# A change to a kernel

A Trainium2 kernel in raw Bass. Each change is traced through the code before it is run; then its result is given, and at the end why.

## The inputs

From the reference program:

~~~python
kernel_name = 'mk_adaln_attn_ffn_d1_seqx_r8_5a3939'
~~~

The reference program's inputs, by name, type and shape:

~~~text
x: float32 [32, 32, 512]
itok_B_0_30: int32 [32]
itok_B_0_7: int32 [32]
L0_cond_weights: float32 [32, 32, 32]
L0_attn_wq: float32 [512, 512]
L0_attn_wk: float32 [512, 512]
L0_attn_wv: float32 [512, 512]
L0_attn_wo: float32 [512, 512]
L0_cond2_W: float32 [512, 512]
L0_cond2_Wr: float32 [8, 512]
L0_cond2_A: float32 [8, 16, 512]
L0_cond2_B: float32 [8, 512, 16]
L0_ffn_up: float32 [16, 32, 128]
L0_ffn_down: float32 [16, 128, 32]
L0_ffn_perm: int32 [512]
~~~

## The kernel

This version passes the check below. Parts that the changes do not touch are left out, as marked.

~~~python
from contextlib import ExitStack
import numpy as np
import concourse.bass as bass
from concourse import mybir
F32 = mybir.dt.float32
F32R = mybir.dt.float32r
I32 = mybir.dt.int32
U32 = mybir.dt.uint32
ALU = mybir.AluOpType
ACT = mybir.ActivationFunctionType
AX_X = mybir.AxisListType.X
P = 128
B, T, D = 32, 32, 512
NH, HD = 32, 16
E, R = 8, 16
FH, FD, FM = 16, 32, 128
LANG_BIAS, SCALING = 5.0, 2.0
KC = D // P
TILES = B * T // P
BT = P // T
GT = 2
G = TILES // GT
N = GT * P
HC = P // HD
XS = 3
# ... lines 26 to 29 left out
for _name, _n in [("ident", P), ("cos", T), ("sin", T), ("causal", T), ("head", HC), ("seq", BT),
                  ("row", KC), ("pos", 1), ("expert", E), ("expert16", E)]:
# ... lines 32 to 54 left out
def build(nc, x, subj, lang, wcond, wq, wk, wv, wo, w2, wr, wa, wb, up, down, perm, consts, out):
    ctx = ExitStack()
    with ctx:
        def sb(name, shape, dt=F32):
            return ctx.enter_context(nc.sbuf_tensor(name, shape, dt))
        def sem(name):
            return ctx.enter_context(nc.semaphore(name))
        WT = {n: sb(f"{n}T", [P, 2, KC, D], F32R) for n in ("wq", "wk", "wv", "wo", "w2")}
# ... lines 63 to 69 stand in the diff
        xs = sb("xs", [P, XS, GT, D])
        wg = sb("wg", [P, TILES, T])
        wbd = sb("wbd", [P, GT, BT, T])
        xc = sb("xc", [P, 2, KC, N], F32R)
        qr = sb("qr", [P, KC, N])
        kr = sb("kr", [P, KC, N])
        rot = sb("rot", [P, 2, N])
        kbd = sb("kbd", [P, KC, BT, HC * T])
        vz = sb("vz", [P, GT, NH // 2, 3 * HD])
        pr = sb("pr", [P, 5, NH // 2, T])
# ... lines 80 to 93 stand in the diff
        raw_r = raw_q[:, 2, :]
        raw_p = raw_q[:, 3, :].bitcast(I32)
        pick = y2[:, :, :, :].rearrange("p s c n -> p (s c n)").rearrange("p (c k) -> p c k", c=KC)
        raw_o = xs[:, 1:3, :, :].rearrange("p a t d -> p (a t) d")
        raw_w2 = raw_k
        bs = x1[:, :, 0:2, :].rearrange("p s a n -> p s (a n)")
        def attn_out(g):
# ... lines 101 to 107 stand in the diff
        hgf = act_flat[:, 3 * N:4 * N]
        _s = [0]
# ... lines 110 to 118 left out
        L, eq, cand, oh1, oh2 = (cut(GT, E) for _ in range(5))
        L2 = cut(GT, E)
        m1, m2, i1, e2, g1, g2 = (cut(GT) for _ in range(6))
        ids = sb("ids", [P, 2, B], I32)
# ... lines 123 to 164 stand in the diff
            if n % 2:
                wait_full(eng, S_scores(n // 8, n // 2 % 4))
            else:
                eng.wait_ge(scored, n // 2 + 1)
# ... lines 169 to 186 stand in the diff
        d_wq2 = sem("d_wq2")
        d_lora, d_up, d_dn, d_wg = sem("d_lora"), sem("d_up"), sem("d_dn"), [sem(f"d_wg{g}") for g in range(G)]
        d_out = [sem(f"d_out{g}") for g in range(G)]
        idx_ready = sem("idx_ready")
        setup = sem("setup")
# ... lines 192 to 198 stand in the diff
        kbd_v, kbd_p, scored = sem("kbd_v"), sem("kbd_p"), sem("scored")
        maxed, shifted, exped = sem("maxed"), sem("shifted"), sem("exped")
        summed, recip, normed, turned = sem("summed"), sem("recip"), sem("normed"), sem("turned")
        pbd_v, pbd_a, pv_done = sem("pbd_v"), sem("pbd_a"), sem("pv_done")
        o_hi = sem("o_hi")
        x1_hi = sem("x1_hi")
# ... lines 205 to 212 stand in the diff
        w_d = {"wq": wq, "wk": wk, "wv": wv, "wo": wo}
        block = ctx.enter_context(nc.Block())
        @block.sync
        def _(sp):
            def load_x(g):
                sp.dma_start(xs[:, g % XS, :, :], x_d[g]).then_inc(d_x[g], 16)
            def load_w(name, dst):
                sp.dma_start(dst, w_d[name].rearrange("(c p) k -> p c k", p=P)).then_inc(d_w[name], 16)
            sp.dma_start(cst[:, :], consts).then_inc(d_cst, 16)
            wq_rows = wq.rearrange("(c p) k -> p c k", p=P)
            for h, landed in ((slice(0, D // 2), d_w["wq"]), (slice(D // 2, D), d_wq2)):
                sp.dma_start(raw_q[:, :, h], wq_rows[:, :, h]).then_inc(landed, 16)
            load_x(0)
            with nc.allow_non_contiguous_dma(reason="512 indices, once"):
                sp.dma_start(permc[:, :], perm.rearrange("(c p) -> p c", p=P)).then_inc(d_permc, 16)
            sp.wait_ge(d_wg[0], 16 * GT)
# ... lines 229 to 231 left out
            wait_prep(sp, "wq")
            sp.dma_start(raw_a, wa.rearrange("e r d -> (e r) d")).then_inc(d_lora, 16)
            for c in range(KC):
                sp.dma_start(raw_b[:, c, :, :], wb[:, P * c:P * c + P, :].rearrange("e p r -> p e r")
                             ).then_inc(d_lora, 16)
# ... lines 237 to 243 stand in the diff
            load_x(1)
# ... lines 245 to 251 stand in the diff
                    sp.dma_start(out_d[g], xs[:, g % XS, :, :]).then_inc(d_out[g], 16)
                if g + XS < G:
                    sp.wait_ge(d_out[g], 16)
                    load_x(g + XS)
            for g in range(G):
                sp.wait_ge(d_out[g], 16 * GT if g == G - 1 else 16)
        @block.gpsimd
        def _(pool):
            pool.memset(vz[:, :, :, :], 0.0).then_inc(vz_zero, 1)
            pool.wait_ge(idx_ready, 1)
            for t in range(TILES):
                pool.indirect_dma_start(out=wg[:, t, :], out_offset=None,
                                        in_=wcond.rearrange("s c d -> (s c) d"),
                                        in_offset=bass.IndirectOffsetOnAxis(ap=idx[:, t:t + 1], axis=0)
                                        ).then_inc(d_wg[t // GT], 16)
            pool.wait_ge(d_permc, 16)
            wait_prep(pool, "wk")
            for c in range(KC):
                pool.indirect_dma_start(out=raw_w2[:, c, :], out_offset=None, in_=w2,
                                        in_offset=bass.IndirectOffsetOnAxis(
                                            ap=permc[:, c:c + 1].bitcast(U32), axis=0)
                                        ).then_inc(d_w["w2"], 16)
            def rope(g, i):
# ... lines 275 to 278 left out
                pool.tensor_tensor(rv, rv, con("sin").unsqueeze(1).to_broadcast([P, 2 * N // T, T]),
                                   ALU.mult).then_inc(rot_sin, 1)
                pool.wait_ge(rot_sin, n + 1)
                wait_read(pool, A(g, (Q, K_)[i // 2] + i % 2))
                pool.tensor_tensor(dst, dst, rv, ALU.add).then_inc(roped, 1)
            def k_blocks(g, t, c):
# ... lines 285 to 289 left out
                pool.tensor_tensor(
# ... lines 291 to 293 left out
                    ALU.mult).then_inc(kbd_p, 1)
            def shift(g, i):
                n = 4 * g + i
                pool.wait_ge(maxed, n + 1)
                pool.tensor_tensor(pr[:, i, :, :], pr[:, i, :, :],
                                   mx[:, i, :].unsqueeze(2).to_broadcast([P, NH // 2, T]),
                                   ALU.subtract).then_inc(shifted, 1)
# ... lines 301 to 333 left out
        def _(pe):
            def mm3(dst, hi_l, lo_l, hi_r, lo_r, start, stop, skip=False):
                pe.matmul(dst, hi_l, hi_r, start=start, stop=False, skip_group_check=skip)
                pe.matmul(dst, hi_l, lo_r, start=False, stop=False, skip_group_check=skip)
                return pe.matmul(dst, lo_l, hi_r, start=False, stop=stop, skip_group_check=skip)
            def prep_w(name, raw):
                pe.wait_ge(d_w[name], 64 if name == "w2" else 16)
                if name == "wq":
                    pe.wait_ge(d_cst, 16)
                for k in range(KC):
# ... lines 344 to 347 left out
                    for c in range(KC):
                        last = pe.transpose(bank(it)[:, P * c:P * c + P], raw[:, c, P * k:P * k + P], ident)
                    last.then_inc(s_full(it), 1)
            def cond(g, t):
# ... lines 352 to 355 left out
                for c in range(KC):
                    last = pe.matmul(bank(it)[:, P * c:P * c + P], xs[:, g % XS, t, P * c:P * c + P],
                                     wbd[:, t, :, :], start=True, stop=True)
                last.then_inc(s_full(it), 1)
            def qk(g, name, first, i):
                W = WT[name]
                if name == "wq" and i == 0:
                    for t in range(GT):
                        wait_read(pe, A(g, COND + t))
                it = A(g, first + i)
                wait_free(pe, it)
                for h in range(2):
                    c = 2 * i + h
                    for k in range(KC):
                        last = mm3(bank(it)[:, N * h:N * h + N],
                                   W[:, 0, k, P * c:P * c + P], W[:, 1, k, P * c:P * c + P],
                                   xc[:, 0, k, :], xc[:, 1, k, :], k == 0, k == KC - 1)
                last.then_inc(s_full(it), 1)
            def v(g, t):
                it = A(g, V + t)
                wait_free(pe, it)
                W = WT["wv"]
                for k in range(KC):
                    last = mm3(bank(it)[:, :], xc[:, 0, k, P * t:P * t + P], xc[:, 1, k, P * t:P * t + P],
                               W[:, 0, k, :], W[:, 1, k, :], k == 0, k == KC - 1)
                last.then_inc(s_full(it), 1)
            def scores(g, i):
# ... lines 383 to 386 left out
                for c in (2 * half, 2 * half + 1):
                    n = 8 * g + 4 * t + c
                    pe.wait_ge((kbd_v, kbd_p)[c % 2], n // 2 + 1)
                    for b in range(BT):
                        at = P * t + T * b
                        last = pe.matmul(bank(it)[T * b:T * b + T, N * (c % 2):N * (c % 2) + N],
# ... lines 393 to 399 stand in the diff
                n = 8 * g + 4 * t + c
                pe.wait_ge(pbd_v, n + 1)
                pe.wait_ge(pbd_a, n + 1)
                for e in range(2):
                    for j in range(4):
                        last = pe.matmul(bank(it)[32 * j:32 * j + 32, P * c:P * c + P],
                                         vz[:, t, 4 * c + j, HD * e:HD * e + 2 * HD],
                                         pbd[:, c % 2, 2 * j + e, :, :],
# ... lines 408 to 452 stand in the diff
                    last = pe.transpose(bank(it)[:, P * t:P * t + P],
# ... lines 454 to 460 stand in the diff
                for k in range(KC):
# ... lines 462 to 497 stand in the diff
                    wait_read(pe, S_down(g, i))
                    for c in (2 * i, 2 * i + 1):
                        for part in range(2):
                            last = pe.matmul(bank(it)[:, :], y2[:, part, c, P * t:P * t + P], unperm[:, c, :],
                                             start=(c == 0 and part == 0), stop=(c == KC - 1 and part == 1),
# ... lines 503 to 520 stand in the diff
                    it = prep("b", part)
                    wait_free(pe, it)
                    for c in range(KC):
                        last = pe.matmul(bank(it)[:, :], bs[:, part, P * c:P * c + P],
                                         pick[:, c, :], start=(c == 0), stop=(c == KC - 1))
                    last.then_inc(s_full(it), 1)
            def prep_ar():
                for name, raw, n in (("a", raw_a, P), ("r", raw_r[0:E, :], E)):
                    it = prep(name)
                    wait_free(pe, it)
                    for k in range(KC):
                        last = pe.transpose(bank(it)[:, n * k:n * k + n], raw[:, P * k:P * k + P],
                                            ident[0:n, 0:n])
                    last.then_inc(s_full(it), 1)
# ... lines 535 to 538 left out
            wait_prep(pe, "wq")
# ... lines 540 to 542 left out
            wait_prep(pe, "wk")
# ... lines 544 to 546 left out
            for k in range(KC):
                it = prep("unperm", k)
                wait_free(pe, it)
                for c in range(KC):
                    if k == 0:
                        pe.wait_ge(pick_ready, c + 1)
                    last = pe.transpose(bank(it)[:, P * c:P * c + P], pick[:, c, P * k:P * k + P].bitcast(F32), ident)
                last.then_inc(s_full(it), 1)
            prep_w("w2", raw_w2)
            prep_b()
            wait_prep(pe, "wv")
# ... lines 558 to 561 left out
            wait_prep(pe, "wo")
# ... lines 563 to 565 left out
            for g in range(G):
# ... lines 567 to 575 left out
                if g:
# ... lines 577 to 582 left out
                    experts_lora(g - 1, 0)
# ... lines 584 to 592 stand in the diff
                    qk(1, "wk", K_, 0)
                    pv(0, 0, 0)
                    pv(0, 0, 1)
                    qk(1, "wk", K_, 1)
# ... lines 597 to 601 left out
                    pv(0, 1, 1)
                    pv(0, 1, 2)
                    wo_proj(0, 0)
# ... lines 605 to 611 stand in the diff
                    pv(g, 0, 2)
                    qk(g + 1, "wq", Q, 1)
                    pv(g, 0, 3)
                    qk(g + 1, "wk", K_, 0)
                    pv(g, 1, 0)
                    qk(g + 1, "wk", K_, 1)
                    pv(g, 1, 1)
                    v(g + 1, 0)
                    pv(g, 1, 2)
                    pv(g, 1, 3)
# ... lines 622 to 632 stand in the diff
                    unpermute(g - 1, 0, (0,))
                    wo_proj(g, 0)
                    pv(g, 1, 0)
# ... lines 636 to 642 left out
                if g + 1 < G:
                    turn_x1(g, 0)
# ... lines 645 to 651 stand in the diff
            unpermute(G - 2, 1, (1,))
# ... lines 653 to 656 left out
            turn_gates(G - 1)
# ... lines 658 to 665 stand in the diff
        @block.scalar
        def _(sc):
            def copy(dst, src):
                return sc.activation(dst, src, ACT.Copy)
            def prep_his(name, n, dst):
                for k in range(n):
                    it = prep(name, k)
                    wait_full(sc, it)
                    copy(dst(k), bank(it)[:, 0:dst(k).free_size()]).then_inc(prep_hi, 1)
            def cond_hi(g, t):
                it = A(g, COND + t)
                wait_full(sc, it)
                copy(xc[:, 0, :, P * t:P * t + P], bank(it)[:, :].rearrange("p (c n) -> p c n", c=KC)
                     ).then_inc(xc_hi, 1)
            def v_out(g, t):
                it = A(g, V + t)
                if g == 0 and t == 0:
                    sc.wait_ge(vz_zero, 1)
                wait_full(sc, it)
                dst = vz[:, t, :, :].rearrange("p q (s f) -> p q s f", f=HD)[:, :, 0:3:2, :]
                copy(dst, bank(it)[:, :].rearrange("p (q s f) -> p q s f", s=2, f=HD)).then_inc(s_free(it), 1)
            def exp(g, i):
                sc.wait_ge(shifted, 4 * g + i + 1)
                sc.activation(pr[:, i, :, :], pr[:, i, :, :], ACT.Exp, scale=float(HD) ** -0.5
                              ).then_inc(exped, 1)
            def gate_exp(g):
                sc.wait_ge(gap, g + 1)
                sc.activation(e2, e2, ACT.Exp).then_inc(gexp, 1)
# ... lines 694 to 700 stand in the diff
                n = 8 * g + 4 * t + c
                sc.wait_ge(turned, 4 * g + 2 * t + c // 2 + 1)
                if n >= 2:
                    wait_pv(sc, n - 2)
                if n == 0:
                    wait_prep(sc, "r", 1)
                src = pT(2 * t + c // 2)[:, HC * (c % 2):HC * (c % 2) + HC, :]
                b = BT - 1
                sc.activation(pbd[:, c % 2, :, b, :], src, ACT.Copy, scale=con("seq")[:, b:b + 1]
                              ).then_inc(pbd_a, 1)
# ... lines 711 to 751 stand in the diff
                    split_hi(S_down(g, 1), y2[:, 0, 2:4, :], y_hi)
            sc.dma_start(ids[:, 0, :], subj.partition_broadcast(P)).then_inc(d_ids, 16)
            sc.dma_start(ids[:, 1, :], lang.partition_broadcast(P)).then_inc(d_ids, 16)
            prep_his("wq", KC, lambda k: WT["wq"][:, 0, k, :])
            cond_hi(0, 0)
# ... lines 757 to 766 stand in the diff
            for k in range(KC):
                it = prep("unperm", k)
                wait_full(sc, it)
                copy(unperm[:, k, :], bank(it)[:, :]).then_inc(s_free(it), 1)
            prep_his("w2", KC, lambda k: WT["w2"][:, 0, k, :])
            wait_full(sc, prep("b", 0))
            copy(bT[:, 0, :], bank(prep("b", 0))[:, :]).then_inc(s_free(prep("b", 0)), 1)
# ... lines 774 to 779 left out
            for g in range(G):
# ... lines 781 to 784 left out
                if g:
                    gate_exp(g - 1)
# ... lines 787 to 793 stand in the diff
                    exp(g, 3)
# ... lines 795 to 797 left out
                    probs_block(g, 0, 2)
# ... lines 799 to 821 stand in the diff
            steps = [0]
# ... lines 823 to 826 left out
            def split_lo(it, hi, lo, s_hi, n_hi):
                ve.wait_ge(s_hi, n_hi)
                src = bank(it)[:, 0:hi.free_size()]
                if len(hi.shape) == 3:
                    src = src.rearrange("p (c n) -> p c n", n=hi.shape[-1])
                wait_full(ve, it)
                ve.tensor_tensor(lo, src, hi.bitcast(F32), ALU.subtract).then_inc(s_free(it), 1)
            def prep_los(name, n, w):
                his = PREP[name] - sum(n for w, n in (("unperm", KC), ("b", 2)) if PREP[name] > PREP[w])
                for k in range(n):
                    it = prep(name, k)
                    split_lo(it, w(k, 0), w(k, 1), prep_hi, his + k + 1)
            def cond_lo(g, t):
                at = slice(P * t, P * t + P)
                split_lo(A(g, COND + t), xc[:, 0, :, at], xc[:, 1, :, at], xc_hi, GT * g + t + 1)
            def blocks(g):
                ve.wait_ge(d_wg[g], 16 * GT)
                if g:
                    wait_full(ve, A(g - 1, COND + 1))
# ... lines 846 to 849 left out
            def rope(g, i):
# ... lines 851 to 860 left out
                ve.tensor_tensor(dst, src.rearrange("p (c d) -> p c d", d=T),
                                 con("cos").unsqueeze(1).to_broadcast([P, 2 * N // T, T]), ALU.mult
                                 ).then_inc(s_free(it), 1)
            def k_blocks(g, t, c):
# ... lines 865 to 869 left out
                ve.tensor_tensor(
# ... lines 871 to 873 left out
                    ALU.mult).then_inc(kbd_v, 1)
            def mask(g, i):
# ... lines 876 to 880 left out
                ve.tensor_tensor(pr[:, i, :, :], bank(it)[:, :].rearrange("p (h s) -> p h s", s=T),
                                 con("causal").unsqueeze(1).to_broadcast([P, NH // 2, T]), ALU.add
                                 ).then_inc(s_free(it), 1)
# ... lines 884 to 900 left out
            def probs_blocks(g, t, c):
# ... lines 902 to 908 left out
                for b in range(BT - 1):
                    i = ve.tensor_scalar(pbd[:, c % 2, :, b, :], src, con("seq")[:, b:b + 1], None, ALU.mult)
                i.then_inc(pbd_v, 1)
# ... lines 912 to 928 stand in the diff
            def gate(ins):
                gsteps[0] += 1
# ... lines 931 to 937 stand in the diff
                experts_, experts16 = (con(n).unsqueeze(1).to_broadcast(wide) for n in ("expert", "expert16"))
                wait_full(ve, it)
                ve.tensor_tensor(L, bank(it)[:, 0:GT * E].rearrange("p (t e) -> p t e", t=GT),
                                 bias[:, GT * g:GT * g + GT, :], ALU.add).then_inc(s_free(it), 1)
# ... lines 942 to 952 left out
                ve.tensor_tensor(e2, m2, m1, ALU.subtract).then_inc(gap, 1)
# ... lines 954 to 956 left out
                gate(ve.tensor_tensor(g2, e2, g1, ALU.mult))
                gate(ve.tensor_tensor(oh1, oh1, w(g1), ALU.mult))
                gate(ve.tensor_tensor(oh2, oh2, w(g2), ALU.mult))
                gate(ve.tensor_tensor(cand, oh1, oh2, ALU.add))
# ... lines 961 to 982 stand in the diff
            ve.wait_ge(d_ids, 32)
            ve.wait_ge(d_cst, 16)
            for b in range(BT):
                at = slice(T * b, T * b + T)
# ... lines 987 to 989 left out
            for b in range(BT):
                at = slice(T * b, T * b + T)
# ... lines 992 to 1005 left out
            for c in range(KC):
                ve.tensor_scalar(pick[:, c, :], raw_p, con("row")[:, c:c + 1], None, ALU.is_equal
                                 ).then_inc(pick_ready, 1)
# ... lines 1009 to 1019 left out
            ve.tensor_copy(bT[:, 1, :], bank(prep("b", 1))[:, :]).then_inc(s_free(prep("b", 1)), 1)
            for g in range(G):
# ... lines 1022 to 1031 left out
                    cond_lo(1, 1)
                if g:
# ... lines 1034 to 1041 stand in the diff
                mask_max(g, 3)
                if g and g + 2 < G:
                    blocks(g + 2)
                sums(g, 0)
                if g == 0:
# ... lines 1047 to 1062 left out
                    o_lo(g, 0)
                    probs_blocks(g, 1, 1)
# ... lines 1065 to 1075 stand in the diff
                    turn(g, 1)
                    probs_blocks(g, 0, 0)
# ... lines 1078 to 1129 left out
                x1_lo(g, 1)
            add_ffn(G - 2, 1)
# ... lines 1132 to 1139 stand in the diff
            add_ffn(G - 1, 1)
_INS = ["x", "itok_B_0_30", "itok_B_0_7", "L0_cond_weights", "L0_attn_wq", "L0_attn_wk", "L0_attn_wv",
# ... lines 1142 to 1160 left out
~~~

## The check

Each version is built for the chip and then run in the instruction-level simulator with its race detector on. The run must end, and the outputs must be finite and agree with the reference within bounds. A version can fail by a data race, a semaphore race, a deadlock, NaN or inf, wrong values, a read of memory that it has not written, or a refusal by the build. The simulator fills memory that was never written with NaN and refuses most reads of bytes that still belong to an earlier tile.

## Change 1, to the kernel above

~~~diff
--- before.py
+++ after.py
@@ -63,7 +63,6 @@
         aT = sb("aT", [P, 2, KC, P], F32R)
         rT = sb("rT", [P, 2, KC, E], F32R)
         bT = sb("bT", [P, 2, D], F32R)
-        upP = sb("upP", [P, 2, KC, 4, FM], F32R)
         dn = sb("dn", [P, FH, FD])
         unperm = sb("unperm", [P, KC, D], F32R)
         cst = sb("cst", [P, CW])
@@ -80,14 +79,15 @@
         pbd = sb("pbd", [P, 2, HC, BT, T])
         x1 = sb("x1", [P, 2, KC, N], F32R)
         y2 = sb("y2", [P, 2, KC, N], F32R)
-        act = sb("act", [P, 4, 2, N])
+        x2 = sb("x2", [P, KC, N])
+        act = sb("act", [P, 2, 4, 2, N])
         hg = sb("hg", [P, 2, N], F32R)
         small = sb("small", [P, 348])
         idx = sb("idx", [P, TILES], U32)
         permc = sb("permc", [P, KC], I32)
-        raw_up = sb("raw_up", [P, KC, FM])[:, :, :]
+        upw = sb("upw", [P, KC, FM])
         raw_q = pbd[:, :, :, :, :].rearrange("p a b c d -> p (a b c d)").rearrange("p (c k) -> p c k", c=KC)
-        raw_k = act[:, :, :, :].rearrange("p a b n -> p (a b n)").rearrange("p (c k) -> p c k", c=KC)
+        raw_k = act[:, 0, :, :, :].rearrange("p a b n -> p (a b n)").rearrange("p (c k) -> p c k", c=KC)
         raw_v = pr[:, 0:4, :, :].rearrange("p a b n -> p (a b n)").rearrange("p (c k) -> p c k", c=KC)
         raw_a = raw_q[:, 0, :]
         raw_b = raw_q[:, 1, :].rearrange("p (c e r) -> p c e r", c=KC, e=E)
@@ -101,7 +101,7 @@
             return y2 if g + 1 < G else xc
         def pT(i):
             return pr[:, (i - 1) % 5, :, :]
-        act_flat = act[:, :, :, :].rearrange("p a b n -> p (a b n)")
+        act_flat = act[:, 0, :, :, :].rearrange("p a b n -> p (a b n)")
         lg = act_flat[0:E, 0:N]
         gex = act_flat[:, N:2 * N].rearrange("p (t e r) -> p t e r", t=GT, e=E)
         hs = act_flat[:, 2 * N:3 * N]
@@ -123,42 +123,55 @@
         def con(name):
             return cst[:, _AT[name][0]:_AT[name][1]]
         ident = con("ident")
-        rings = {r: [ctx.enter_context(nc.psum_tensor(f"ps_{r}{i}", [P, 512], F32)) for i in range(2)]
-                 for r in "ASCD"}
-        full = {r: [sem(f"{r}{i}_full") for i in range(2)] for r in "ASCD"}
-        free = {r: [sem(f"{r}{i}_free") for i in range(2)] for r in "ASCD"}
+        BANKS = {"A": 2, "S": 2, "F": 4}
+        rings = {r: [ctx.enter_context(nc.psum_tensor(f"ps_{r}{i}", [P, 512], F32)) for i in range(n)]
+                 for r, n in BANKS.items()}
+        full = {r: [sem(f"{r}{i}_full") for i in range(n)] for r, n in BANKS.items()}
+        free = {r: [sem(f"{r}{i}_free") for i in range(n)] for r, n in BANKS.items()}
         def A(g, k):
             return "A", 8 * g + k
         def S_scores(g, i):
             return "S", 4 * g + 2 * max(0, g - 1) + i
         def S_down(g, h):
             return "S", 4 * min(g + 2, G) + 2 * g + h
-        def C(g, k):
-            return "C", NPREP - D_PREP + 10 * g + k
-        PREP = {"wq": 0, "wk": 4, "wv": 8, "wo": 12, "unperm": 16, "w2": 20, "b": 24, "a": 26, "r": 27}
-        NPREP = 28
+        F_AT = {}
+        def f_fill(*names):
+            for name in names:
+                F_AT[name] = len(F_AT)
+        PREP = {"wq": KC, "wk": KC, "wv": KC, "wo": KC, "unperm": KC, "w2": KC, "b": 2, "a": 1, "r": 1}
+        for _n, _k in PREP.items():
+            f_fill(*((_n, k) for k in range(_k)))
+        def f_ffn(g):
+            f_fill((g, "XT", 1), (g, "LR"), (g, "LH"), (g, "LT"), (g, "W", 0), (g, "W", 1), (g, "GTR"))
+            f_fill(*((g, "UP", r, j) for r in range(2) for j in range(4)))
+        f_fill((0, "PV", 0), (0, "PV", 1), (0, "WO", 0), (0, "XT", 0), (0, "WO", 1))
+        for _g in range(1, G - 1):
+            f_ffn(_g - 1)
+            f_fill((_g, "PV", 0), (_g - 1, "UN", 0), (_g - 1, "UN", 1), (_g, "PV", 1), (_g, "WO", 0),
+                   (_g, "XT", 0), (_g, "WO", 1))
+        f_ffn(G - 2)
+        f_fill((G - 1, "PV", 0), (G - 2, "UN", 0), (G - 1, "WO", 0), (G - 1, "PV", 1), (G - 1, "XT", 0),
+               (G - 2, "UN", 1), (G - 1, "WO", 1))
+        f_ffn(G - 1)
+        f_fill((G - 1, "UN", 0), (G - 1, "UN", 1))
+        def Fi(*name):
+            return "F", F_AT[name]
         def prep(name, k=0):
-            n = PREP[name] + k
-            return "DC"[n // 2 % 2], n // 4 * 2 + n % 2
-        D_PREP = sum(n // 2 % 2 == 0 for n in range(NPREP))
-        def Dd(g, k):
-            return "D", D_PREP + 12 * g + k
+            return Fi(name, k)
         COND, Q, K_, V = 0, 2, 4, 6
-        PV, WO, XT, LR, LH, LT, GTR = 0, 2, 4, 6, 7, 8, 9
-        W_, UP, UN = 0, 2, 10
         def bank(item):
             r, n = item
-            return rings[r][n % 2]
+            return rings[r][n % BANKS[r]]
         def wait_free(eng, item):
             r, n = item
-            if n >= 2:
-                eng.wait_ge(free[r][n % 2], n // 2)
+            if n >= BANKS[r]:
+                eng.wait_ge(free[r][n % BANKS[r]], n // BANKS[r])
         def wait_full(eng, item):
             r, n = item
-            eng.wait_ge(full[r][n % 2], n // 2 + 1)
+            eng.wait_ge(full[r][n % BANKS[r]], n // BANKS[r] + 1)
         def wait_read(eng, item):
             r, n = item
-            eng.wait_ge(free[r][n % 2], n // 2 + 1)
+            eng.wait_ge(free[r][n % BANKS[r]], n // BANKS[r] + 1)
         def wait_prep(eng, name, n=4):
             wait_read(eng, prep(name, n - 1))
         def wait_scored(eng, n):
@@ -169,18 +182,13 @@
         def wait_pv(eng, n):
             tile, c = n // 4, n % 4
             if c == 3:
-                wait_full(eng, C(tile // GT, PV + tile % GT))
+                wait_full(eng, Fi(tile // GT, "PV", tile % GT))
             else:
                 eng.wait_ge(pv_done, 3 * tile + c + 1)
-        def wait_down(eng, g, c):
-            if c % 2:
-                wait_full(eng, S_down(g, c // 2))
-            else:
-                eng.wait_ge(downed, 2 * g + c // 2 + 1)
         def s_full(item):
-            return full[item[0]][item[1] % 2]
+            return full[item[0]][item[1] % BANKS[item[0]]]
         def s_free(item):
-            return free[item[0]][item[1] % 2]
+            return free[item[0]][item[1] % BANKS[item[0]]]
         d_x = [sem(f"d_x{g}") for g in range(G)]
         d_cst, d_ids, d_permc = sem("d_cst"), sem("d_ids"), sem("d_permc")
         d_w = {n: sem(f"d_{n}") for n in ("wq", "wk", "wv", "wo", "w2")}
@@ -192,7 +200,7 @@
         wbd_ready = sem("wbd_ready")
         vz_zero = sem("vz_zero")
         prep_hi = sem("prep_hi")
-        pick_ready, up_hi, up_ready = sem("pick_ready"), sem("up_hi"), sem("up_ready")
+        pick_ready = sem("pick_ready")
         bs_hi, bs_ready = sem("bs_hi"), sem("bs_ready")
         xc_hi = sem("xc_hi")
         rot_shuf, rot_sin, roped = sem("rot_shuf"), sem("rot_sin"), sem("roped")
@@ -205,8 +213,6 @@
         gstep, gex_ready = sem("gstep"), sem("gex_ready")
         gap, gexp = sem("gap"), sem("gexp")
         hg_hi, hg_ready = sem("hg_hi"), sem("hg_ready")
-        x2_hi = sem("x2_hi")
-        downed = sem("downed")
         y_hi = sem("y_hi")
         x_d = x.rearrange("(g t b) c d -> g (b c) t d", g=G, t=GT)
         out_d = out.rearrange("(g t b) c d -> g (b c) t d", g=G, t=GT)
@@ -237,7 +243,7 @@
             sp.dma_start(raw_r[0:E, :], wr).then_inc(d_lora, 16)
             sp.dma_start(raw_p, perm.partition_broadcast(P)).then_inc(d_lora, 16)
             for j in range(4):
-                sp.dma_start(raw_up[FD * j:FD * j + FD, :, :],
+                sp.dma_start(upw[FD * j:FD * j + FD, :, :],
                              up.rearrange("(c j) d m -> j d c m", j=4)[j]).then_inc(d_up, 16)
             sp.dma_start(dn[:, :, :], down.rearrange("h m d -> m h d")).then_inc(d_dn, 16)
             wait_prep(sp, "wo")
@@ -245,7 +251,7 @@
             load_x(2)
             for g in range(G):
                 for t in range(GT):
-                    wait_read(sp, Dd(g, UN + t))
+                    wait_read(sp, Fi(g, "UN", t))
                     if g == G - 1:
                         sp.dma_start(out_d[g, :, t, :], xs[:, g % XS, t, :]).then_inc(d_out[g], 16)
                 if g < G - 1:
@@ -393,7 +399,7 @@
                                          qr[:, c, at:at + T], kbd[:, c, b, :], start=True, stop=True)
                     last.then_inc(scored if c % 2 == 0 else s_full(it), 1)
             def pv(g, t, c):
-                it = C(g, PV + t)
+                it = Fi(g, "PV", t)
                 if c == 0:
                     wait_free(pe, it)
                     wait_read(pe, A(g, V + t))
@@ -408,45 +414,45 @@
                                          start=(e == 0), stop=(e == 1), skip_group_check=True)
                 last.then_inc(pv_done if c < KC - 1 else s_full(it), 1)
             def wo_proj(g, t):
-                it = C(g, WO + t)
+                it = Fi(g, "WO", t)
                 wait_free(pe, it)
-                wait_read(pe, C(g, PV + t))
+                wait_read(pe, Fi(g, "PV", t))
                 W, o = WT["wo"], attn_out(g)
                 for k in range(KC):
                     last = mm3(bank(it)[:, :], o[:, 0, k, P * t:P * t + P], o[:, 1, k, P * t:P * t + P],
                                W[:, 0, k, :], W[:, 1, k, :], k == 0, k == KC - 1)
                 last.then_inc(s_full(it), 1)
             def turn_x1(g, t):
-                it = C(g, XT + t)
+                it = Fi(g, "XT", t)
                 wait_free(pe, it)
-                wait_read(pe, C(g, WO + t))
+                wait_read(pe, Fi(g, "WO", t))
                 for c in range(KC):
                     last = pe.transpose(bank(it)[:, P * c:P * c + P], xs[:, g % XS, t, P * c:P * c + P], ident)
                 last.then_inc(s_full(it), 1)
             def lora_down(g):
-                it = C(g, LR)
+                it = Fi(g, "LR")
                 wait_free(pe, it)
                 for t in range(GT):
-                    wait_read(pe, C(g, XT + t))
+                    wait_read(pe, Fi(g, "XT", t))
                 for k in range(KC):
                     last = mm3(bank(it)[0:E, 0:N], rT[:, 0, k, :], rT[:, 1, k, :],
                                x1[:, 0, k, :], x1[:, 1, k, :], k == 0, k == KC - 1)
                 last.then_inc(s_full(it), 1)
-                it = C(g, LH)
+                it = Fi(g, "LH")
                 wait_free(pe, it)
                 for k in range(KC):
                     last = mm3(bank(it)[:, 0:N], aT[:, 0, k, :], aT[:, 1, k, :], x1[:, 0, k, :], x1[:, 1, k, :],
                                k == 0, k == KC - 1)
                 last.then_inc(s_full(it), 1)
             def turn_logits(g):
-                it = C(g, LT)
+                it = Fi(g, "LT")
                 wait_free(pe, it)
-                wait_read(pe, C(g, LR))
+                wait_read(pe, Fi(g, "LR"))
                 for t in range(GT):
                     last = pe.transpose(bank(it)[:, E * t:E * t + E], lg[:, P * t:P * t + P], ident[0:E, 0:E])
                 last.then_inc(s_full(it), 1)
             def turn_gates(g):
-                it = C(g, GTR)
+                it = Fi(g, "GTR")
                 wait_free(pe, it)
                 pe.wait_ge(gex_ready, g + 1)
                 for t in range(GT):
@@ -454,7 +460,7 @@
                                         gex[:, t, :, :].rearrange("p e r -> p (e r)"), ident)
                 last.then_inc(s_full(it), 1)
             def experts_base(g, c):
-                it = Dd(g, W_ + c // 2)
+                it = Fi(g, "W", c // 2)
                 if c % 2 == 0:
                     wait_free(pe, it)
                 W, h = WT["w2"], c % 2
@@ -462,36 +468,39 @@
                     mm3(bank(it)[:, N * h:N * h + N], W[:, 0, k, P * c:P * c + P], W[:, 1, k, P * c:P * c + P],
                         x1[:, 0, k, :], x1[:, 1, k, :], h == 0 and k == 0, False, skip=True)
             def experts_lora(g, i):
-                it = Dd(g, W_ + i)
+                it = Fi(g, "W", i)
                 pe.wait_ge(hg_ready, g + 1)
                 for h in range(2):
                     c = 2 * i + h
                     last = mm3(bank(it)[:, N * h:N * h + N], bT[:, 0, P * c:P * c + P], bT[:, 1, P * c:P * c + P],
                                hg[:, 0, :], hg[:, 1, :], False, h == 1, skip=True)
                 last.then_inc(s_full(it), 1)
-            def ffn_up(g, i):
-                it = Dd(g, UP + i)
-                wait_free(pe, it)
-                wait_read(pe, Dd(g, W_ + i // 4))
-                c = i // 2
-                for h in range(2):
-                    j = 2 * (i % 2) + h
-                    last = mm3(bank(it)[:, N * h:N * h + N], upP[:, 0, c, j, :], upP[:, 1, c, j, :],
-                               y2[:, 0, c, :], y2[:, 1, c, :], True, True)
-                last.then_inc(s_full(it), 1)
+            def ffn_up(g, r):
+                wait_read(pe, Fi(g, "W", r))
+                for c in (2 * r, 2 * r + 1):
+                    for j in range(4):
+                        it = Fi(g, "UP", r, j)
+                        if c % 2 == 0:
+                            wait_free(pe, it)
+                        at = slice(FD * j, FD * j + FD)
+                        last = pe.matmul(bank(it)[:, N * (c % 2):N * (c % 2) + N], upw[at, c, :], x2[at, c, :],
+                                         start=True, stop=True)
+                        if c % 2:
+                            last.then_inc(s_full(it), 1)
             def ffn_down(g, c):
                 it = S_down(g, c // 2)
                 if c % 2 == 0:
                     wait_free(pe, it)
-                for i in range(2):
-                    wait_read(pe, Dd(g, UP + 2 * c + i))
+                    for j in range(4):
+                        wait_read(pe, Fi(g, "UP", c // 2, j))
                 for j in range(4):
                     last = pe.matmul(bank(it)[32 * j:32 * j + 32, N * (c % 2):N * (c % 2) + N],
-                                     dn[:, 4 * c + j, :], act[:, (2 * c + j // 2) % 4, j % 2, :],
+                                     dn[:, 4 * c + j, :], act[:, c // 2, j, c % 2, :],
                                      start=True, stop=True)
-                last.then_inc(downed if c % 2 == 0 else s_full(it), 1)
+                if c % 2:
+                    last.then_inc(s_full(it), 1)
             def unpermute(g, t, halves=(0, 1)):
-                it = Dd(g, UN + t)
+                it = Fi(g, "UN", t)
                 for i in halves:
                     if i == 0:
                         wait_free(pe, it)
@@ -503,18 +512,6 @@
                                              skip_group_check=True)
                     if i == 1:
                         last.then_inc(s_full(it), 1)
-            def ffn_first(g):
-                for i in range(4):
-                    ffn_up(g, i)
-                ffn_down(g, 0)
-                ffn_up(g, 4)
-                ffn_up(g, 5)
-                ffn_down(g, 1)
-            def ffn_last(g):
-                ffn_up(g, 6)
-                ffn_up(g, 7)
-                ffn_down(g, 2)
-                ffn_down(g, 3)
             def prep_b():
                 pe.wait_ge(bs_ready, 1)
                 for part in range(2):
@@ -584,9 +581,7 @@
                     experts_lora(g - 1, 1)
                 scores(g, 3)
                 if g:
-                    ffn_first(g - 1)
-                    if g + 1 < G:
-                        ffn_last(g - 1)
+                    ffn_up(g - 1, 0)
                 if g == 0:
                     qk(1, "wq", Q, 0)
                     qk(1, "wq", Q, 1)
@@ -605,7 +600,12 @@
                     pv(0, 1, 3)
                 elif g + 1 < G:
                     qk(g + 1, "wq", Q, 0)
+                    ffn_up(g - 1, 1)
+                    ffn_down(g - 1, 0)
+                    ffn_down(g - 1, 1)
                     pv(g, 0, 0)
+                    ffn_down(g - 1, 2)
+                    ffn_down(g - 1, 3)
                     unpermute(g - 1, 0)
                     pv(g, 0, 1)
                     unpermute(g - 1, 1)
@@ -622,11 +622,12 @@
                     wo_proj(g, 0)
                     v(g + 1, 1)
                 else:
-                    ffn_up(g - 1, 6)
-                    ffn_up(g - 1, 7)
+                    ffn_up(g - 1, 1)
+                    ffn_down(g - 1, 0)
+                    ffn_down(g - 1, 1)
                     pv(g, 0, 0)
+                    pv(g, 0, 1)
                     ffn_down(g - 1, 2)
-                    pv(g, 0, 1)
                     ffn_down(g - 1, 3)
                     pv(g, 0, 2)
                     pv(g, 0, 3)
@@ -645,7 +646,7 @@
                     wo_proj(g, 1)
                 if g == 0:
                     wait_prep(pe, "r", 1)
-                    pe.wait_ge(up_ready, 4)
+                    pe.wait_ge(d_up, 64)
                     wait_prep(pe, "unperm")
                     pe.wait_ge(d_dn, 16)
             turn_x1(G - 1, 1)
@@ -658,8 +659,10 @@
             experts_base(G - 1, KC - 1)
             experts_lora(G - 1, 0)
             experts_lora(G - 1, 1)
-            ffn_first(G - 1)
-            ffn_last(G - 1)
+            ffn_up(G - 1, 0)
+            ffn_up(G - 1, 1)
+            for c in range(KC):
+                ffn_down(G - 1, c)
             for half in range(2):
                 for t in range(GT):
                     unpermute(G - 1, t, (half,))
@@ -694,7 +697,7 @@
             def gelu_table(g):
                 sc.activation(unused[:, g:g + 1], con("pos"), ACT.Gelu)
             def h_out(g):
-                it = C(g, LH)
+                it = Fi(g, "LH")
                 wait_full(sc, it)
                 copy(hs, bank(it)[:, 0:N]).then_inc(s_free(it), 1)
             def probs_block(g, t, c):
@@ -711,41 +714,41 @@
             def split_hi(it, dst, s):
                 wait_full(sc, it)
                 copy(dst, bank(it)[:, :].rearrange("p (c n) -> p c n", n=dst.shape[-1])).then_inc(s, 1)
-            def gelu(g, i):
-                it = Dd(g, UP + i)
-                n = 8 * g + i
-                wait_full(sc, it)
-                if n >= 4:
-                    wait_down(sc, (n - 4) // 8, (n - 4) % 8 // 2)
-                sc.activation(act[:, i % 4, :, :], bank(it)[:, :].rearrange("p (h n) -> p h n", h=2), ACT.Gelu
-                              ).then_inc(s_free(it), 1)
-            def x2_his(g):
+            def gelu(g, r):
+                for j in range(4):
+                    it = Fi(g, "UP", r, j)
+                    wait_full(sc, it)
+                    if g and j == 0:
+                        wait_full(sc, S_down(g - 1, r))
+                    sc.activation(act[:, r, j, :, :], bank(it)[:, :].rearrange("p (h n) -> p h n", h=2), ACT.Gelu
+                                  ).then_inc(s_free(it), 1)
+            def x2_out(g):
                 for i in range(2):
-                    split_hi(Dd(g, W_ + i), y2[:, 0, 2 * i:2 * i + 2, :], x2_hi)
+                    it = Fi(g, "W", i)
+                    wait_full(sc, it)
+                    copy(x2[:, 2 * i:2 * i + 2, :], bank(it)[:, :].rearrange("p (c n) -> p c n", n=N)
+                         ).then_inc(s_free(it), 1)
             def ffn(g):
                 last = g == G - 2
-                for i in range(6):
-                    gelu(g, i)
+                gelu(g, 0)
                 if last:
                     probs_block(g + 1, 0, 0)
-                    gelu(g, 6)
-                    gelu(g, 7)
+                    gelu(g, 1)
                     probs_block(g + 1, 0, 1)
                     probs_block(g + 1, 0, 2)
                     probs_block(g + 1, 0, 3)
                     split_hi(S_down(g, 0), y2[:, 0, 0:2, :], y_hi)
                     exp(g + 1, 2)
                     exp(g + 1, 3)
-                    split_hi(C(g + 1, PV), attn_out(g + 1)[:, 0, :, 0:P], o_hi)
+                    split_hi(Fi(g + 1, "PV", 0), attn_out(g + 1)[:, 0, :, 0:P], o_hi)
                     split_hi(S_down(g, 1), y2[:, 0, 2:4, :], y_hi)
                     probs_block(g + 1, 1, 0)
                     probs_block(g + 1, 1, 1)
                     probs_block(g + 1, 1, 2)
                     probs_block(g + 1, 1, 3)
                 else:
+                    gelu(g, 1)
                     split_hi(S_down(g, 0), y2[:, 0, 0:2, :], y_hi)
-                    gelu(g, 6)
-                    gelu(g, 7)
                     if g + 1 < G:
                         probs_block(g + 1, 0, 0)
                         probs_block(g + 1, 0, 1)
@@ -757,10 +760,6 @@
             cond_hi(0, 1)
             prep_his("wk", KC, lambda k: WT["wk"][:, 0, k, :])
             prep_his("wv", KC, lambda k: WT["wv"][:, 0, k, :])
-            sc.wait_ge(d_up, 64)
-            for j in range(4):
-                sc.activation(upP[:, 0, :, j, :], raw_up, ACT.Copy, scale=con("seq")[:, j:j + 1]
-                              ).then_inc(up_hi, 1)
             prep_his("wo", KC, lambda k: WT["wo"][:, 0, k, :])
             sc.wait_ge(d_lora, 16 * (3 + KC))
             copy(bs[:, 0, :], raw_q[:, 1, :]).then_inc(bs_hi, 1)
@@ -787,7 +786,7 @@
                     gelu_table(g - 1)
                     if g + 1 < G:
                         cond_hi(g + 1, 1)
-                    x2_his(g - 1)
+                    x2_out(g - 1)
                     ffn(g - 1)
                 if g + 1 < G:
                     exp(g, 2)
@@ -799,23 +798,23 @@
                     probs_block(g, 0, 3)
                 if g < G - 1:
                     probs_block(g, 1, 0)
-                    split_hi(C(g, PV), attn_out(g)[:, 0, :, 0:P], o_hi)
+                    split_hi(Fi(g, "PV", 0), attn_out(g)[:, 0, :, 0:P], o_hi)
                     probs_block(g, 1, 1)
                     probs_block(g, 1, 2)
                     probs_block(g, 1, 3)
                 if g + 1 < G:
                     v_out(g + 1, 0)
-                split_hi(C(g, PV + 1), attn_out(g)[:, 0, :, P:2 * P], o_hi)
+                split_hi(Fi(g, "PV", 1), attn_out(g)[:, 0, :, P:2 * P], o_hi)
                 if g + 1 < G:
                     v_out(g + 1, 1)
-                split_hi(C(g, XT), x1[:, 0, :, 0:P], x1_hi)
+                split_hi(Fi(g, "XT", 0), x1[:, 0, :, 0:P], x1_hi)
                 if g + 2 < G:
                     cond_hi(g + 2, 0)
-                split_hi(C(g, XT + 1), x1[:, 0, :, P:2 * P], x1_hi)
+                split_hi(Fi(g, "XT", 1), x1[:, 0, :, P:2 * P], x1_hi)
             h_out(G - 1)
             gate_exp(G - 1)
             gelu_table(G - 1)
-            x2_his(G - 1)
+            x2_out(G - 1)
             ffn(G - 1)
         @block.vector
         def _(ve):
@@ -912,17 +911,17 @@
             def o_lo(g, t):
                 at = slice(P * t, P * t + P)
                 o = attn_out(g)
-                split_lo(C(g, PV + t), o[:, 0, :, at], o[:, 1, :, at], o_hi, GT * g + t + 1)
+                split_lo(Fi(g, "PV", t), o[:, 0, :, at], o[:, 1, :, at], o_hi, GT * g + t + 1)
             def add_x(g, t):
-                it = C(g, WO + t)
+                it = Fi(g, "WO", t)
                 wait_full(ve, it)
                 ve.tensor_tensor(xs[:, g % XS, t, :], bank(it)[:, :], xs[:, g % XS, t, :], ALU.add
                                  ).then_inc(s_free(it), 1)
             def x1_lo(g, t):
                 at = slice(P * t, P * t + P)
-                split_lo(C(g, XT + t), x1[:, 0, :, at], x1[:, 1, :, at], x1_hi, GT * g + t + 1)
+                split_lo(Fi(g, "XT", t), x1[:, 0, :, at], x1[:, 1, :, at], x1_hi, GT * g + t + 1)
             def logits_out(g):
-                it = C(g, LR)
+                it = Fi(g, "LR")
                 wait_full(ve, it)
                 ve.tensor_copy(lg, bank(it)[0:E, 0:N]).then_inc(s_free(it), 1)
             gsteps = [0]
@@ -931,7 +930,7 @@
                 ins.then_inc(gstep, 1)
                 ve.wait_ge(gstep, gsteps[0])
             def gates(g):
-                it = C(g, LT)
+                it = Fi(g, "LT")
                 wide = [P, GT, E]
                 def w(v):
                     return v.unsqueeze(2).to_broadcast(wide)
@@ -961,22 +960,19 @@
                 ve.tensor_scalar(gex, cand.unsqueeze(3).to_broadcast([P, GT, E, R]), SCALING, None,
                                  ALU.mult).then_inc(gex_ready, 1)
             def gate_h(g):
-                it = C(g, GTR)
+                it = Fi(g, "GTR")
                 wait_full(ve, it)
-                wait_read(ve, C(g, LH))
+                wait_read(ve, Fi(g, "LH"))
                 ve.tensor_tensor(hgf, bank(it)[:, 0:N], hs, ALU.mult).then_inc(s_free(it), 1)
                 wait_read(ve, it)
                 ve.tensor_copy(hg[:, 0, :], hgf).then_inc(hg_hi, 1)
                 ve.wait_ge(hg_hi, g + 1)
                 ve.tensor_tensor(hg[:, 1, :], hgf, hg[:, 0, :].bitcast(F32), ALU.subtract).then_inc(hg_ready, 1)
-            def x2_lo(g, i):
-                at = slice(2 * i, 2 * i + 2)
-                split_lo(Dd(g, W_ + i), y2[:, 0, at, :], y2[:, 1, at, :], x2_hi, 2 * g + i + 1)
             def y_lo(g, i):
                 at = slice(2 * i, 2 * i + 2)
                 split_lo(S_down(g, i), y2[:, 0, at, :], y2[:, 1, at, :], y_hi, 2 * g + i + 1)
             def add_ffn(g, t):
-                it = Dd(g, UN + t)
+                it = Fi(g, "UN", t)
                 wait_full(ve, it)
                 ve.tensor_tensor(xs[:, g % XS, t, :], bank(it)[:, :], xs[:, g % XS, t, :], ALU.add
                                  ).then_inc(s_free(it), 1)
@@ -1034,8 +1030,6 @@
                     gates(g - 1)
                     gate_h(g - 1)
                     k_blocks(g, 1, 2)
-                    x2_lo(g - 1, 0)
-                    x2_lo(g - 1, 1)
                 mask_max(g, 2)
                 if g and g + 1 < G:
                     cond_lo(g + 1, 1)
@@ -1065,11 +1059,6 @@
                     blocks(2)
                     probs_blocks(g, 1, 2)
                     probs_blocks(g, 1, 3)
-                    for j in range(4):
-                        ve.wait_ge(up_hi, j + 1)
-                        ve.scalar_tensor_tensor(out=upP[:, 1, :, j, :], in0=raw_up, scalar=con("seq")[:, j:j + 1],
-                                                in1=upP[:, 0, :, j, :].bitcast(F32), op0=ALU.mult, op1=ALU.subtract
-                                                ).then_inc(up_ready, 1)
                 elif g + 1 < G:
                     sums(g, 1)
                     turn(g, 0)
@@ -1132,8 +1121,6 @@
             logits_out(G - 1)
             gates(G - 1)
             gate_h(G - 1)
-            x2_lo(G - 1, 0)
-            x2_lo(G - 1, 1)
             y_lo(G - 1, 0)
             y_lo(G - 1, 1)
             add_ffn(G - 1, 0)
~~~

### Trace

1. The diff, hunk by hunk.
 - SBUF: `upP` goes (16 KiB per partition). `x2 [P, KC, N]` arrives (4 KiB), `act` gains a leading 2 (8 KiB more), and `raw_up` becomes `upw`.
 - `raw_k` and `act_flat` now view `act[:, 0]`.
 - PSUM rings "A","S","C","D" of two banks become A 2, S 2, F 4. `F_AT` numbers the F items, and `PREP` changes from a table of offsets to a table of counts.
 - `bank` and the wait helpers use `BANKS[r]`. `wait_down`, `up_hi`, `up_ready`, `x2_hi` and `downed` go.
 - Sync: DMA target `upw`, waits on `UN`.
 - PE: F items, a row-tiled `ffn_up`, re-indexed `ffn_down`, new order of FFN work.
 - Scalar: `gelu(g, r)`, `x2_out`, no `upP` copies. Vector: no `x2_lo`, no `upP` low part, renamed items.

2. Space. Per partition the total changes by -16 + 4 + 8 = -4 KiB. PSUM holds 2 + 2 + 4 = 8 banks, the full count. Both fit.

3. Bank arithmetic. The F prep items are wq 0-3, wk 4-7, wv 8-11, wo 12-15, unperm 16-19, w2 20-23, b 24-25, a 26, r 27. Item 4 is in bank 0: `wait_free` asks free[0] >= 1, `wait_full` asks full[0] >= 2. Consistent, one full and one free increment per item.

4. `ffn_up`. Does it put two row tiles in one bank? `UP, r, j` for j = 0..3 are four consecutive items, so four different banks, and row tile j stays in its own. The PSUM page of the Trainium skill makes different row tiles in one bank a collision; here it is avoided. Operands `upw[at, c, :]` and `x2[at, c, :]` both start at 32j, a legal row position, and both are F32. Head 4c+j: `upw[32j+d, c, m]` is loaded from `up[4c+j, d, m]`, and `x2` row 32j+d of chunk c is feature 128c+32j+d. The second `start=True` (c odd) clears only bits; the columns written for c even are complete sums. The values hold.

5. `x2`. Writer: `x2_out`, one copy per W item, which also gives the item's only free increment now that `x2_lo` is gone. Reader: `ffn_up(g, r)` after `wait_read(pe, Fi(g, "W", r))`. Rewrite for the next g: the scalar waits for W(g) full, and PE issues that after `ffn_up(g-1, 1)`. The tensor-engine page of the Trainium skill says matmuls complete in program order, so the old reads are done. Closed.

6. `act`. `gelu(g, r)` writes `act[:, r, j]`; for g > 0 it waits for `S_down(g - 1, r)` full, incremented by `ffn_down(g-1, 2r+1)`, the last reader of that half. `ffn_down` at even c waits for all four UP reads of its half. Does the alias with `lg`, `gex`, `hs`, `hgf` in half 0 hurt? `gelu(g, 0)` follows UP full, which follows the W read, which follows `hg_ready`; their readers are finished by then. Closed.

7. `y2`. At a middle g, `split_hi(Fi(g, "PV", 0), attn_out(g)...)` overwrites `y2`. Item PV 0 becomes full at `pv(g, 0, 3)`, and `unpermute(g-1, 0)` and `unpermute(g-1, 1)` stand before `pv(g, 0, 2)` on PE. Closed.

8. Who still uses `PREP` as offsets? `wait_prep` and `prep` take `name, n - 1` through `F_AT`, so they are fine. But vector's `prep_los` is outside every hunk:
`his = PREP[name] - sum(n for w, n in (("unperm", KC), ("b", 2)) if PREP[name] > PREP[w])`
`split_lo(it, w(k, 0), w(k, 1), prep_hi, his + k + 1)`
 - Old table: wq 0, wk 4, wv 8, wo 12, w2 20-4 = 16, a 26-6 = 20, r 27-6 = 21. These are the counts of `prep_hi` increments before each name, one per scalar copy, without unperm and b.
 - New table: for wq, PREP is 4; 4 > 4 is false, 4 > 2 is true, so his = 2. The same 2 comes out for wk, wv, wo and w2. For a and r: 1 > 4 and 1 > 2 are false, so his = 1.

9. First trips. wq k=0 waits for `prep_hi` >= 3, k=1 for 4, k=2 for 5, k=3 for 6. Scalar's wq copies bring it only to 4. Values 5 and 6 come from `prep_his("wk", ...)` k=0,1, after `cond_hi(0, 0)` and `cond_hi(0, 1)`. Is this a hang? wk k=0 and k=1 need banks 0 and 1 free. Bank 0 is freed by wq k=0, which passes at 3. Bank 1 is freed by wq k=1, which passes at 4. Then k=2 needs the first wk copy. It is a hang if vector runs `prep_los("wq")` before the `blocks(0)` that the cond matmuls need, or if PE places wk's transposes after `wait_prep(pe, "wq")`. Both places are left out, so the hang remains possible, not shown.

10. Suppose the wq stage passes, with `prep_hi` at 6 or more. wk k=2 waits for 2+2+1 = 5, already met, where 7 is needed (4 wq + 3 wk). The other wait in `split_lo` is `wait_full(ve, it)` on item 6, the very wait that scalar makes before `copy(dst(k), bank(it)...)` into `WT["wk"][:, 0, 2, :]`. PE's transposes release both engines at once: scalar writes the hi part while vector reads it as `hi.bitcast(F32)`. Nothing orders these two. wk k=3 waits for 6 where 8 is needed, the same fault.

11. Does something else on vector raise the order? For wv the waits are 3 to 6 where 9 to 12 are needed. For wo they are 3 to 6 against 13 to 16, and for w2 3 to 6 against 17 to 20. Each is met long before. `wait_full` again concerns only PE's fill. Both engines also read the same PSUM bank in that window, which the PSUM page of the Trainium skill calls a collision, reads against reads included. Besides, vector's `s_free` may fire before scalar has read the bank, so PE's next fill can run into scalar's read. The fault is systematic.

12. Later values. Reads of stale or never-written hi bytes could also fail the check, but the unordered pair comes before them.

13. Weighing. The new FFN path, with its row tiles and F ring, holds where printed. The stale `his` does not: from wk k=2 on, vector reads hi weights that scalar is still writing. A hang at wq k=3 ranks second because it depends on left-out order. The forecast is a data race on `WT[...]` in `split_lo`, called from `prep_los`.

Verdict before the run: it fails with a data race (chance of passing: 3 in 100).

### Result

The version failed with a data race.

~~~text
PsumBankConflict: PSUM bank conflict (core 0): Activation READ(ps_F2) and the earlier DVE READ(ps_F2) both use PSUM bank 6, partitions 0-31, and nothing orders them: the earlier instruction is DVE instruction #23 and engine Activation is only synchronized with DVE instructions through #17.
Prior Instruction I-2856 : DVE TensorTensor wait:S[F2_full]>=2 out=[dt.float32r@wkT_set+3072:[[4096, 128], [1, 512]]] in=[dt.float32@ps_F2_set:[[512, 128], [1, 512]], dt.float32@wkT_set+1024:[[4096, 128], [1, 512]]] op=AluOpType.subtract  update:S[F2_free]++1
Current Instruction I-2455 : ACT Activation wait:S[F2_full]>=2 out=[dt.float32r@wkT_set+1024:[[4096, 128], [1, 512]]] in=[dt.float32@ps_F2_set:[[512, 128], [1, 512]], 0, 1, 0] func=ActivationFunctionType.Copy  update:S[prep_hi]++1
~~~

## Trying a fix

Step 10 found it: `wkT_set+3072` and `wkT_set+1024` are wk's lo and hi parts at k=2, and both engines wait only for `F2_full` >= 2, item 6. `his` must again count earlier `prep_hi` copies, taken from `F_AT`, without `unperm` and `b`.

~~~diff
--- before.py
+++ after.py
@@ -832,5 +832,5 @@
                 ve.tensor_tensor(lo, src, hi.bitcast(F32), ALU.subtract).then_inc(s_free(it), 1)
             def prep_los(name, n, w):
-                his = PREP[name] - sum(n for w, n in (("unperm", KC), ("b", 2)) if PREP[name] > PREP[w])
+                his = F_AT[name, 0] - sum(PREP[v] for v in ("unperm", "b") if F_AT[name, 0] > F_AT[v, 0])
                 for k in range(n):
                     it = prep(name, k)
~~~

The offsets become 0, 4, 8, 12 for wq to wo, 16 for w2, 20 for a and 21 for r, so each low part waits for its own hi copy and the scalar's bank read precedes the vector's. No space or count changes. What remains is the F ring, never run past the preparation: `XT, 0` now needs `UN, 0` read at a middle g, and vector's order there is left out, so a hidden deadlock is possible. A pass is more likely. Chance of passing: 72 in 100.

The patched version passed the check.

The pass confirms the offsets, and no deadlock showed, the risk the try hung on vector's left-out order; the patched version was not run on a chip. The patch cures the fault and gives up no part of the change; only the overlap that was the race goes. "both engines wait only for `F2_full`" is inexact: `ve.wait_ge(s_hi, n_hi)` also waited, for `prep_hi` >= 5, already met. No other printed line uses `PREP` as offsets.

## Why change 1 failed

The rule is on the PSUM page of the Trainium skill: two engines that access one bank and quadrant at the same time collide, read against read included. Before the change the offsets in `PREP` made each low part wait for its own hi copy, which put the scalar's bank read first. A chip is exposed too: besides the collision, vector may read hi weights before scalar writes them, and `s_free` no longer shows that scalar has read the bank. This is not run on a chip.

The trace in hindsight. The forecast was right. Steps 8 and 10 decided it: the stale `his`, and wk k=2 as the first unprotected tile. The reported pair is the two PSUM reads, which step 11 gives; step 10 led with the SBUF pair in `WT["wk"]`, the same missing wait. One detail is false: step 13 puts the possible hang at wq k=3, but by step 9's own thresholds it would come first at wq k=2, which waits for 5 while the wq copies give only 4. That hang rested on left-out lines; the result settles it for this run, since vector reached wk k=2. It would have come from the same `his`, and the patched version has neither fault. Its pass also agrees with the closures of steps 2 to 7 in the simulator.

To carry over. When a table changes meaning from offsets to sizes, look up every remaining use of its name outside the diff and recompute each semaphore threshold for every entry. A threshold that is too low can also drop the order between two engines reading one PSUM bank.
